# A change to a kernel

A Trainium2 kernel in raw Bass. Each change is traced through the code before it is run; then its result is given, and at the end why.

## The inputs

From the reference program:

~~~python
kernel_name = 'mk_adj_resnorm_d4_adj_64_10cda7'
~~~

The reference program's inputs, by name, type and shape:

~~~text
x: float32 [4096, 64]
adj: float32 [4096, 4096]
L0_gnn_weight: float32 [4, 64, 64]
L1_gnn_W_gat: float32 [64, 64]
L1_gnn_a_gat: float32 [128, 1]
L1_gnn_w_ih_e: float32 [192, 128]
L1_gnn_w_hh_e: float32 [192, 64]
L1_gnn_b_ih_e: float32 [192]
L1_gnn_b_hh_e: float32 [192]
L1_gnn_w_ih_n: float32 [192, 64]
L1_gnn_w_hh_n: float32 [192, 64]
L1_gnn_b_ih_n: float32 [192]
L1_gnn_b_hh_n: float32 [192]
L2_gnn_weight: float32 [64, 64]
L2_gnn_bias: float32 [64]
L3_gnn_weight: float32 [64, 64]
L3_gnn_bias: float32 [64]
~~~

## The kernel

This version passes the check below. Parts that the changes do not touch are left out, as marked.

~~~python
from contextlib import ExitStack
import numpy as np
import concourse.bass as bass
from concourse import mybir
ALU = mybir.AluOpType
ACT = mybir.ActivationFunctionType
AX_X = mybir.AxisListType.X
F32 = mybir.dt.float32
BF16 = mybir.dt.bfloat16
I16 = mybir.dt.int16
U8 = mybir.dt.uint8
P = 128
N = 4096
F = 64
NB = N // P
QC = 1024
NQ = N // QC
GB = 4
NS = NB // GB
HALF = 512
CB = QC // P
RING = 4
SLOTS = NQ * NS
# ... lines 24 to 38 left out
def adjacency_stack(nc, adjT, x, xT, cheb_w, gatWT, gat_a2, wieT, wheT, bie, bhe, winT, whnT, bin_, bhn,
                    w2, b2, w3, b3, out):
    adj_slots = adjT.rearrange("(g k p) (q c) -> p g k q c", k=GB, p=P, c=QC)
    codes_dram = nc.dram_tensor("codes", [SLOTS, 2, P, GB * HALF], U8, kind="Internal").ap()
    ctx = ExitStack()
    with ctx:
        def sb(name, shape, dt=F32):
            return ctx.enter_context(nc.sbuf_tensor(name, shape, dt))
        def sem(name):
            return ctx.enter_context(nc.semaphore(name))
        ps = ctx.enter_context(nc.psum_tensor("ps", [P, 8, HALF], F32))
# ... lines 50 to 52 left out
        Y = sb("Y", [P, NB, F])
# ... lines 54 to 59 left out
        stats = sb("stats", [P, 10, NB])
# ... lines 61 to 81 left out
        w3_sb = sb("w3_sb", [F, F])
# ... lines 83 to 87 left out
        def carve(words, reset=None):
# ... lines 89 to 92 left out
            assert at[0] <= WORK, at[0]
# ... lines 94 to 101 left out
        linked_in = sets[0][:, GB * HALF:2 * GB * HALF].bitcast(BF16).rearrange("p (q h c) -> p q h c", q=NQ, h=2)
        mask, later = (w[:, 0:GB * HALF].bitcast(BF16).rearrange("p (t k c) -> p t k c", t=2, k=GB) for w in sets)
        xT_parts = [w[0:F, GB * HALF:2 * GB * HALF] for w in sets]
        codes = carve(2 * GB * HALF // 4).bitcast(U8).rearrange("p (t k c) -> p t k c", t=2, k=GB)
# ... lines 106 to 108 left out
        assert at[0] <= WORK - 2 * GB * QC
# ... lines 110 to 119 left out
        h2T = carve(HALF)
# ... lines 121 to 132 left out
        U_COLS = 128
        KD = F + 5
        ROWS = 96
        fold_hi = carve(4 * HALF, 0).rearrange("p (i c) -> p i c", c=HALF)
        aggT = carve(N // 2)
        angles = carve(3 * QC).rearrange("p (u c) -> p u c", u=3)
        fold_odd = carve(8 * HALF).rearrange("p (i c) -> p i c", c=HALF)
        assert at[0] == 11 * QC
        U = carve(NB * U_COLS).rearrange("p (b f) -> p b f", f=U_COLS)
        U_E, U_POS, U_NEG, U_B, U_A = range(F, F + 5)
        dist_region = carve(N)
        UT = dist_region[0:ROWS, :]
        signs_w = dist_region[MOVE:MOVE + 3, 0:N // 2].bitcast(BF16)
        signs_m = dist_region[MOVE:MOVE + 3, N // 2:N].bitcast(BF16)
# ... lines 147 to 153 stand in the diff
        sums2_in = [turn_in[:]] * 3 + [x_moved_words[:, 0:QC]]
        points = ring[:, 1, 2:4, :].rearrange("p k c -> p (k c)").rearrange("p (b f) -> p b f", f=F)
        rooms = [fold_odd[:, 4 * i:4 * i + 4, :].rearrange("p i c -> p (i c)").rearrange("p (b f) -> p b f", f=F)
                 for i in range(2)]
        def strip(quad):
            return ring[:, 2 + quad % 2].rearrange("p k (t c) -> p (k t) c", c=HALF)
        def strip_part(quad, t):
            return ring[:, 2 + quad % 2].rearrange("p k (i t c) -> p t (k i) c", i=2, t=2)[:, t]
        def own_blocks(slot, s):
            first = slot[:, 0, s * GB * P:(s * GB + 1) * P]
            return bass.AP(first.tensor, first.offset, [first.ap[0], (QC + P, GB), (1, P)])
        UNITS = NQ * (NQ + 1) // 2 * CB
        TURN_OF = (0, 1, 4, 5, 2, 3, 6, 7)
        class Unit:
            def __init__(self, n, J, I, k):
                self.n, self.J, self.I, self.k = n, J, I, k if J == I else TURN_OF[k]
                k = self.k
                self.off = J != I
                self.rows = J * CB + k
# ... lines 173 to 175 left out
        off_left = [(J, I, k) for I in range(NQ) for J in range(I) for k in range(CB)]
        own_left = [(I, I, k) for I in range(NQ) for k in range(CB)]
        units, off_units, own_units = [], [], []
        for five in range(UNITS // 5):
            for kind in "OODOD" if five < UNITS // 5 - 1 else "OOODD":
                left, stream = (off_left, off_units) if kind == "O" else (own_left, own_units)
                u = Unit(len(units), *left.pop(0))
                u.place = len(stream)
                stream.append(u)
                units.append(u)
        for stream in (off_units, own_units):
            for u, before, after in zip(stream, [None] + stream, stream[1:] + [None]):
                u.first = not before or before.I != u.I
                u.last = not after or after.I != u.I
        ends = [u for u in units if u.last]
        for stream in (off_units, own_units):
            done = 0
            for u in stream:
                u.kept_before = done
                if u.last:
                    done = ends.index(u) + 1
        for u in units:
            u.sums = 4 if u.off else 5
            u.edges = ring[:, 0, u.place % 4, :] if u.off else ring[:, 1, u.place % 2, :]
        for u in off_units:
            u.offs = u.place
            u.quad = u.place // GB
            u.cols = slice(u.place % GB * P, (u.place % GB + 1) * P)
# ... lines 204 to 222 stand in the diff
            products_end.append(n - 1)
        def unit_at(n):
            return units[n] if 0 <= n < UNITS else None
        def off_at(n):
            u = unit_at(n)
            return u if u and u.off else None
        PAIRS = 2 * NS
        L2_TILES = [(Q, s) for part in ((0, 1, 2, 3), (4, 5), (6, 7)) for Q in (0, 1) for s in part]
        L2_TILES += [(Q, s) for Q in (2, 3) for s in range(NS)]
        def ends_at(Q):
            return L2_TILES.index((Q, NS - 1))
# ... lines 234 to 236 left out
        GROUPS = ((0, 1), (2,), (3,))
        ROOT_AT, SCALE_AT = (21, 29), (22, 30)
        ACT_ONLY = 12
        def wait_for_room(eng, i):
            if i == 1:
                eng.wait_ge(pair_used, 2 + 2 * (SLOTS - RING + 2))
            if i in (2, 3):
                eng.wait_ge(pair_used, 2 + 2 * SLOTS)
            if i >= DECAYS:
                eng.wait_ge(decay_used, i - DECAYS + 1)
# ... lines 247 to 284 left out
        part_made = [[sem(f"part{m}_made{l}") for m in range(3)] for l in (1, 2)]
# ... lines 286 to 315 left out
        decay_used = sem("decay_used")
# ... lines 317 to 336 left out
        root_made = sem("root_made")
        inv_made = sem("inv_made")
        sum_made = sem("sum_made")
        angle_made = sem("angle_made")
        g_made = sem("g_made")
        weighted = sem("weighted")
        gathered = sem("gathered")
# ... lines 344 to 350 stand in the diff
        mirror_added = sem("mirror_added")
        moved_made = sem("moved_made")
        moved_kept = sem("moved_kept")
        points_made = sem("points_made")
        scale_steps = sem("scale_steps")
        scales_made = sem("scales_made")
# ... lines 357 to 372 left out
        SCALE2_STEPS = 18
        NORM_SUMS = 5
        class Tile:
            def __init__(self, t):
                self.t = t
                self.p, rest = divmod(t, SLOTS)
# ... lines 379 to 387 left out
                self.ranked = self.t if self.p == 0 else self.t - SLOTS if self.p == 2 else None
                self.half = self.p // 2
                self.rows = ((0,), (1, 2), (3,))[self.p]
        tiles = [Tile(t) for t in range(3 * SLOTS)]
        turns0 = 3 * NQ
        held, last_use, in_slot = [None] * RING0, [-1] * RING0, [0] * RING0
        kept = set()
        for a in tiles:
            want = (a.q, a.g)
            if a.t % SLOTS == 0:
# ... lines 398 to 405 left out
            else:
                a.slot = held.index(want)
# ... lines 408 to 410 left out
            a.room = ring[:, a.slot] if a.slot < RING else spare[:, a.slot - RING]
# ... lines 412 to 419 left out
        def _(sp):
            def wait_for_last_use(t):
                sp.wait_ge(tile_multiplied, t + 1)
                sp.wait_ge(tile_masked, t + 1)
                if t >= SLOTS:
                    sp.wait_ge(tile_signed, min(t + 1 - SLOTS, SLOTS))
            for a in tiles:
# ... lines 427 to 430 left out
                sp.dma_start(a.room, adj_slots[:, a.g:a.g + 1, :, a.q:a.q + 1, :].rearrange(
# ... lines 432 to 444 left out
            for u in range(2):
                sp.wait_ge(codes_stored[u], SLOTS * 16)
# ... lines 447 to 451 left out
            sp.wait_ge(pair_used, 2 + 2 * (SLOTS - RING + 1))
# ... lines 453 to 458 left out
            def load_off(u):
                r = u.place // 2 % 2
                b = u.J * CB + u.k
                src = adj_slots[:, b // GB:b // GB + 1, b % GB:b % GB + 2, u.I:u.I + 1, :].rearrange(
                    "p a k b c -> p (a k) (b c)")
                sp.dma_start(ring[:, 0, 2 * r:2 * r + 2], src).then_inc(edges_in[0][r], 16)
            def load_own(u):
                src = adj_slots[:, u.rows // GB:u.rows // GB + 1, u.rows % GB, u.I:u.I + 1, :].rearrange(
                    "p a b c -> p (a b c)")
                sp.dma_start(u.edges, src).then_inc(edges_in[1][u.place % 2], 16)
            def load_strip(quad):
                J, I = units[quad_ends[quad]].J, units[quad_ends[quad]].I
                for t in range(2):
                    first = t * HALF + quad % 2 * 2 * P
                    src = adj_slots[:, I * 2:(I + 1) * 2, :, J:J + 1, first:first + 2 * P].rearrange(
                        "p g k b c -> p (g k) (b c)")
                    sp.dma_start(strip_part(quad, t), src).then_inc(strip_in[quad % 2], 16)
            for r in (2, 3):
                sp.wait_ge(pair_used, 2 + 2 * (SLOTS - RING + r + 1))
                load_strip(r - 2)
            wait_for_codes_read(SLOTS - 2)
            load_off(off_units[0])
            sp.wait_ge(decay_used, SLOTS - 2)
            for u in own_units[0:2]:
                load_own(u)
            wait_for_codes_read(SLOTS)
            load_off(off_units[2])
            turns = [(own_units[i - 2].n + 1, 0, i) for i in range(2, len(own_units))]
            turns += [(off_units[i - 3].n + 1, 1, i) for i in range(4, len(off_units), 2)]
            turns += [(quad_ends[q - 2] + 1, 2, q) for q in range(2, len(quad_ends))]
            for done, kind, i in sorted(turns):
                if kind == 0:
                    sp.wait_ge(gathered, done)
                    load_own(own_units[i])
                if kind == 1:
                    sp.wait_ge(gathered, done)
# ... lines 495 to 499 left out
        def _(pool):
            steps = [0]
            def step(ins):
                steps[0] += 1
                ins.then_inc(pool_steps, 1)
                pool.wait_ge(pool_steps, steps[0])
            def diagonal(ap, base, fill, width):
                step(nc.gpsimd.affine_select(out=ap, in_=ap, compare_op=ALU.not_equal, fill=fill, base=base,
                                             pattern=[[-1, width]], channel_multiplier=1))
# ... lines 509 to 534 left out
            for i in range(SLOTS):
# ... lines 536 to 539 left out
            def copy_last_signs(h):
                cols = slice(3 * QC + h * HALF, 3 * QC + (h + 1) * HALF)
                pool.wait_ge(ut_copied, 4 + h)
                nc.gpsimd.tensor_scalar(signs_w[:, cols], UT[F:F + 3, cols], -FAR / DIST_SCALE, None,
# ... lines 544 to 548 left out
            for u in units:
                pool.wait_ge(g_made, u.n + 1)
                if u.off:
# ... lines 552 to 555 left out
                if u.n in (LAST_AT + 3, LAST_AT + 5):
                    pool.wait_ge(weighted, u.n + 1)
                    copy_last_signs((u.n - LAST_AT - 3) // 2)
        @block.tensor
        def _(pe):
            def first(n):
# ... lines 562 to 566 left out
                for c in range(8):
                    b = n * 8 + c
                    part = xT_parts[n // 2][:, b % (NB // 2) * P:(b % (NB // 2) + 1) * P]
                    mm = nc.tensor.matmul(ps[:, 4 + n % 2, c * F:(c + 1) * F], part, w_first[:], start=True, stop=True)
                mm.then_inc(first_ready, 1)
            def att_weights():
                pe.wait_ge(first_read, 4)
                nc.tensor.matmul(ps[:, 4, 0:2], gatWT_sb[:], gat_a_sb[:], start=True, stop=True)
                nc.tensor.matmul(ps[:, 4, F:2 * F], w3_pick[:], w3_sb[:], start=True, stop=True)
                nc.tensor.matmul(ps[:, 5, 0:3 * F], gatWT_sb[:], winT_sb[:], start=True, stop=True).then_inc(
                    gat_ready, 1)
            def rank(a):
                u = a.ranked % 2
                for j in range(GB):
                    k = GB - 1 - j
                    bank = (2, 3, 6, 7)[k]
# ... lines 583 to 585 left out
                    nc.tensor.matmul(ps[:, bank, :], later_or_self[:], mask[:, u, k, :], start=True, stop=False)
                    mm = nc.tensor.matmul(ps[:, bank, :], minus_ones[:], later[:, u, j, :], start=False, stop=True)
                    if j % 2:
                        mm.then_inc(rank_ready, 1)
            def count(a):
                u = a.t % 2
                pe.wait_ge(tile_signed, a.t - SLOTS + 1)
                if a.s == 0:
                    if a.turn == NQ:
                        pe.wait_ge(codes_made, 2 * SLOTS)
                    else:
                        pe.wait_ge(counts_copied, a.turn - NQ)
                for h in range(2):
                    for k in range(GB):
                        mm = nc.tensor.matmul(ps[k * 32:(k + 1) * 32, 6 + h, :], ones[:],
                                              signs[:, u, k, h * HALF:(h + 1) * HALF], start=a.s == 0,
                                              stop=a.s == NS - 1)
                mm.then_inc(counts_made, 1)
            def turn(n):
                last = tiles[n * NS]
                pe.wait_ge(product_copied, 2 * (n + 1))
                for c in range(CB):
                    mm = nc.tensor.matmul(ps[:, last.banks + c // 4, (c % 4) * P:(c % 4 + 1) * P],
                                          turn_in[:, c * P:(c + 1) * P], turn_w[:, last.p, :], start=True, stop=True)
                mm.then_inc(turned, 1)
                if last.p == 1:
# ... lines 612 to 622 left out
            for a in tiles:
# ... lines 624 to 633 left out
                for pair in range(2):
                    for h in range(2):
                        start, stop = a.s == 0 and pair == 0, a.s == NS - 1 and pair == 1
                        cols = slice(h * HALF, (h + 1) * HALF)
                        for i in range(2):
                            k = 2 * pair + i
                            mm = nc.tensor.matmul(ps[i * F:(i + 1) * F, a.banks + h, :], rows_of(a, k),
                                                  a.room[:, k, cols], start=start, stop=stop)
# ... lines 642 to 644 left out
                if a.t == 2 * SLOTS:
                    pe.wait_ge(counts_copied, NQ)
                    pe.wait_ge(counts_read, NQ)
                if a.p == 1:
                    count(a)
                else:
                    rank(a)
                if 3 <= a.t < 7:
                    first(a.t - 3)
# ... lines 654 to 656 left out
            pe.wait_ge(row_added, 4 * SLOTS)
            pe.wait_ge(codes_made, 4 * SLOTS)
# ... lines 659 to 694 left out
            def hidden(n, blocks):
                pe.wait_ge(sums_weighted, n + 1)
                pe.wait_ge(scores_read, n + 1)
                for c in blocks:
                    bank, cols = 5 + c % 3, slice(c * P, (c + 1) * P)
                    if c >= 3:
                        pe.wait_ge(hid_read, n * CB + c - 2)
                    nc.tensor.matmul(ps[:, bank, :], hT[:, cols], w_hid[:].rearrange("p g n -> p (g n)"),
                                     start=True, stop=True)
                    nc.tensor.matmul(ps[:, bank, 0:3 * F], turn_in[:, cols], w_edge[:], start=False, stop=True,
                                     skip_group_check=True)
                    nc.tensor.matmul(ps[:, bank, 4 * F:7 * F], weighted_in[:, cols], w_att[:], start=False, stop=True,
                                     skip_group_check=True).then_inc(hid_ready, 1)
            def turn_rows(n):
# ... lines 709 to 711 left out
                for j in range(CB // 2):
                    two = Y[:, n * CB + 2 * j:n * CB + 2 * j + 2, :].rearrange("p c f -> p (c f)")
# ... lines 714 to 721 left out
            for q in range(NQ):
                for m in range(PAIRS):
# ... lines 724 to 742 left out
                    for i in range(2):
# ... lines 744 to 747 left out
                        for h in range(2):
                            cols = slice(h * HALF, (h + 1) * HALF)
# ... lines 750 to 755 left out
                            for t in range(3):
                                part = parts[:, g * GB + k, t * F:(t + 1) * F]
                                nc.tensor.matmul(ps[0:F, 2 + h, :], part, more[:, pair, i, cols],
                                                 start=start and t == 0, stop=stop and t == 2)
                                mm = nc.tensor.matmul(ps[F:P, 2 + h, :], part, less[:, pair, i, cols],
                                                      start=start and t == 0, stop=stop and t == 2)
                    mm.then_inc(pair_used, 1)
            def decayed(i):
# ... lines 764 to 775 left out
                for k in range(GB):
                    for h in range(2):
                        w = decay[i % DECAYS][:, k, h * HALF:(h + 1) * HALF].bitcast(BF16)
                        nc.tensor.matmul(ps[:, 2 * Q + h, :], parts2[:, s * GB + k, 0:2 * F], w,
                                         start=s == 0 and k == 0, stop=False)
                for k in (0, 2):
                    for h in range(2):
                        for t in range(2):
                            w = decay[i % DECAYS][:, k + t, h * HALF:(h + 1) * HALF].bitcast(BF16)
# ... lines 785 to 787 left out
                mm.then_inc(decay_used, 1)
# ... lines 789 to 795 left out
            def turn_nodes(n):
                pe.wait_ge(ext_ready, n + 1)
                for c in range(CB):
                    mm = nc.tensor.transpose(ps[:, 2 * n + c // 4, (c % 4) * P:(c % 4 + 1) * P], U[:, n * CB + c, :],
                                             ident[:])
                mm.then_inc(uv_ready, 1)
            def wait_for_copies(n):
                pe.wait_ge(ut_copied, n)
                pe.wait_ge(vt_copied, n)
                pe.wait_ge(vt_tail_copied, n)
# ... lines 806 to 812 stand in the diff
                    mm = nc.tensor.transpose(ps[:, 7, c * P:(c + 1) * P], U[:, 3 * CB + h * GB + c, :], ident[:])
                mm.then_inc(uv_ready, 1)
            turn_h(3)
            score(3)
            for i in range(3):
                decayed(i)
            spread_shares(3)
# ... lines 820 to 830 left out
            def distances(u):
                if u.first:
                    wait_for_copies(COPIED[u.I])
                if u.n >= 2:
                    pe.wait_ge(sum_made, u.n - 1)
                for h in range(2):
                    cols = slice(u.I * QC + h * HALF, u.I * QC + (h + 1) * HALF)
                    mm = nc.tensor.matmul(ps[:, u.banks + h, :], UT[:, u.rows * P:(u.rows + 1) * P], VT[:, cols],
                                          start=True, stop=True)
                mm.then_inc(dist_ready, 1)
            def push_apart(u):
                if u.first:
                    pe.wait_ge(signs_copied, 2 * min(u.I + 1, 3))
                if u.first and u.I == 3:
                    pe.wait_ge(last_signs_copied, 4)
                pe.wait_ge(prod_made, u.n + 1)
                for h in range(2):
                    cols = slice(u.I * QC + h * HALF, u.I * QC + (h + 1) * HALF)
                    mm = nc.tensor.matmul(ps[:, u.banks + h, :], signs_w[:, u.rows * P:(u.rows + 1) * P],
# ... lines 850 to 864 stand in the diff
                if h == 0:
                    pe.wait_ge(g_made, u.n + 1)
                if u.offs or h:
                    pe.wait_ge(mirror_weighted, 2 * u.offs + h)
                else:
                    pe.wait_ge(sum2_copied, 2 * NQ)
# ... lines 871 to 873 left out
                mm.then_inc(g_turned, 1)
            def gather(u):
                pe.wait_ge(weighted, u.n + 1)
                pe.wait_ge(points_made, 2 * (u.J + 1))
                if u.n == 0:
                    wait_for_copies(3)
# ... lines 880 to 885 stand in the diff
                mm.then_inc(gathered, 1)
            def mirror_products(quad, c):
                u = units[quad_ends[quad]]
                if c == 0:
                    pe.wait_ge(points_made, 2 * (u.I + 1))
                    pe.wait_ge(mirror_weighted, 2 * GB * (quad + 1))
# ... lines 892 to 898 stand in the diff
                                          start=c == 0, stop=c == CB - 1)
                if c == CB - 1:
                    mm.then_inc(mirrored, 1)
            for i in range(12, SLOTS - 1):
                decayed(i)
                if i in SUM_AT:
                    fold_sums(SUM_AT.index(i))
                if i in TURN_AT:
                    turn_nodes(TURN_AT.index(i))
                if i == SLOTS - 3:
                    distances(units[0])
            for n in range(LAST_PERIOD):
                if unit_at(n):
                    push_apart(units[n])
                if unit_at(n + 1):
                    distances(units[n + 1])
                if off_at(n - 2):
                    turn_g(units[n - 2], 1)
                if unit_at(n - 2):
                    gather(units[n - 2])
                for quad, c in products[n]:
                    mirror_products(quad, c)
                if off_at(n - 1):
                    turn_g(units[n - 1], 0)
                if n in MOVED_AT:
                    move_x(MOVED_AT.index(n))
                if n in (LAST_AT, LAST_AT + 2):
                    turn_last_nodes((n - LAST_AT) // 2)
                if n == 0:
                    decayed(SLOTS - 1)
# ... lines 929 to 931 left out
            pe.wait_ge(direct_added, len(ends))
            pe.wait_ge(mirror_added, len(quad_ends))
            for n in range(NQ):
                for j in range(GB):
                    for h in range(2):
                        cols = slice(n * HALF + j * P, n * HALF + (j + 1) * P)
                        mm = nc.tensor.matmul(ps[:, 2 * n + h, j * P:(j + 1) * P], aggT[h * F:(h + 1) * F, cols],
                                              spread[h * F:(h + 1) * F, :], start=True, stop=True)
                mm.then_inc(agg_turned, 1)
        def copy_product(act, n):
            last = tiles[n * NS]
# ... lines 943 to 945 left out
            nc.scalar.activation(turn_in[:, HALF:QC], ps[:, last.banks + 1, :], ACT.Copy).then_inc(product_copied, 1)
        def split_act(act):
            for t in range(NQ + 2):
                for m in range(3):
                    n = t - m
                    if 0 <= n < NQ:
# ... lines 952 to 956 left out
                        rest = (Y if m else X)[:, blocks, :]
# ... lines 958 to 963 left out
        def _(act):
# ... lines 965 to 982 left out
            put(w3_sb[:], w3)
            put(b2_sb[:], b2.broadcast_to([P, F]))
            put(b3_sb[:], b3.broadcast_to([P, F]))
            def make_codes(a):
# ... lines 987 to 989 left out
                for i, (bank, k) in enumerate(((6, 2), (2, 0))):
                    act.wait_ge(rank_ready, 2 * a.ranked + i + 1)
                    nc.scalar.activation(codes[:, u, k:k + 2, :].rearrange("p k c -> p (k c)"),
                                         ps[:, bank:bank + 2, :].rearrange("p k c -> p (k c)"), ACT.Relu,
# ... lines 994 to 997 left out
            def make_signs(a):
                u = a.t % 2
                waits_for_tile(act, a)
                if a.t - SLOTS >= 2:
                    act.wait_ge(counts_made, a.t - SLOTS - 1)
                else:
                    act.wait_ge(first_read, 5)
                    act.wait_ge(rank_ready, 2 * SLOTS)
                    act.wait_ge(linked_summed, NQ)
                nc.scalar.activation(signs[:, u].rearrange("p k c -> p (k c)"), a.room.rearrange("p k c -> p (k c)"),
# ... lines 1008 to 1024 left out
            for u in range(2):
                act.wait_ge(codes_stored[u], SLOTS * 16)
# ... lines 1027 to 1030 left out
            def copy_sums(n):
# ... lines 1032 to 1034 left out
                nc.scalar.activation(weighted_in[:, HALF:QC], ps[:, 1, :], ACT.Copy).then_inc(sums_copied[1], 1)
                nc.scalar.activation(turn_in[:, HALF:QC], ps[:, 3, :], ACT.Copy).then_inc(sums_copied[1], 1)
# ... lines 1037 to 1122 left out
            def copy_sums2(Q):
                act.wait_ge(decay_used, ends_at(Q) + 1)
# ... lines 1125 to 1128 left out
                nc.scalar.activation(sums2_in[Q][:, HALF:QC], ps[:, 2 * Q + 1, :], ACT.Copy).then_inc(sum2_copied, 1)
            def root2(g):
                quarters_in = GROUPS[g]
# ... lines 1132 to 1137 left out
            def copy_nodes(n):
# ... lines 1139 to 1141 left out
                nc.scalar.activation(UT[:, cols], banks[0:ROWS], ACT.Copy, scale=-2.0 * DIST_SCALE).then_inc(
# ... lines 1143 to 1179 left out
            for i in range(14, SLOTS):
                make_decays(i)
                if i in SUM_AT:
                    copy_sums2(SUM_AT.index(i))
                if i in ROOT_AT:
                    root2(ROOT_AT.index(i))
                if i - 1 in OUT_AT:
                    copy_nodes(OUT_AT.index(i - 1))
            def copy_last_nodes(h):
                act.wait_ge(vt_copied, 4 + h)
                cols = slice(3 * QC + h * HALF, 3 * QC + (h + 1) * HALF)
                nc.scalar.activation(UT[:, cols], ps[0:ROWS, 7, :], ACT.Copy, scale=-2.0 * DIST_SCALE).then_inc(
# ... lines 1192 to 1252 left out
            def square_rows(n):
                act.wait_ge(centred, n + 1)
                blocks = slice(n * CB, (n + 1) * CB)
                nc.scalar.activation(rooms[1][:, blocks, :], Y[:, blocks, :], ACT.Square).then_inc(far_squared, 1)
# ... lines 1257 to 1289 left out
        def _(dve):
            V = nc.vector
            def steps_on(s, base=0):
                n = [0]
                def step(ins):
                    n[0] += 1
                    ins.then_inc(s, 1)
                    dve.wait_ge(s, base + n[0])
                return step
            def norm_sums(n, squares):
                count = [0]
                def step(ins):
                    count[0] += 1
                    ins.then_inc(norm0_steps, 1)
                    dve.wait_ge(norm0_steps, (n - 1) * NORM_SUMS + count[0])
# ... lines 1305 to 1318 left out
            def norm_rows(l, n):
                blocks = slice(n * CB, (n + 1) * CB)
                V.tensor_tensor(X[:, blocks, :], Y[:, blocks, :],
                                stats[:, 5, blocks].unsqueeze(2).broadcast_to([P, CB, F]),
                                ALU.mult).then_inc(normed[l], 1)
# ... lines 1324 to 1360 left out
            def copy_product_dve(n):
                last = tiles[n * NS]
# ... lines 1363 to 1365 left out
                V.tensor_copy(turn_in[:, 0:HALF], ps[:, last.banks, :]).then_inc(product_copied, 1)
            def read_turned(n):
                last = tiles[n * NS]
                dve.wait_ge(turned, n + 1)
                turned_rows = ps[:, last.banks:last.banks + 2, :].rearrange("p a (c f) -> p (a c) f", f=2 * F)
                if last.p == 0:
                    V.tensor_copy(T1[:, last.blocks, :], turned_rows[:, :, 0:F])
                if last.p == 1:
                    V.scalar_tensor_tensor(T2[:, last.blocks, :], turned_rows[:, :, 0:F], 2.0, X[:, last.blocks, :],
# ... lines 1375 to 1379 left out
                V.tensor_tensor(Y[:, last.blocks, :], turned_rows[:, :, F:2 * F], Y[:, last.blocks, :],
                                ALU.add).then_inc(turn_read, 1)
                if last.p == 1:
                    dve.wait_ge(counts_turned, n - NQ + 1)
                    V.tensor_copy(degrees[:, last.blocks, :],
                                  ps[:, 2, 0:2 * CB].rearrange("p (c n) -> p c n", n=2)).then_inc(counts_read, 1)
                if last.p == 2:
                    dve.wait_ge(turn_read, n + 1)
                    norm_sums(last.q + 1, T1[:, last.blocks, :])
            rows_added = [0]
            def add_rows(a, k):
                edges = a.room[:, k, :]
# ... lines 1392 to 1399 left out
            def make_masks(a):
# ... lines 1401 to 1403 left out
                if n == SLOTS:
                    dve.wait_ge(counts_made, SLOTS)
                first = a.half * HALF
                V.tensor_scalar(mask[:, u], a.room[:, :, first:first + HALF], 0.0, None, ALU.not_equal).then_inc(
# ... lines 1408 to 1455 left out
            def split():
                for t in range(NQ + 1):
                    for m in range(2):
                        n = t - m
                        if 0 <= n < NQ:
# ... lines 1461 to 1464 left out
                            V.tensor_tensor(Y[:, blocks, :], (Y if m else X)[:, blocks, :],
# ... lines 1466 to 1469 left out
            def gate_step(n, first):
                count = [first]
                def step(ins):
                    count[0] += 1
                    ins.then_inc(gate_steps, 1)
                    dve.wait_ge(gate_steps, n * GATE_STEPS + count[0])
                return step
            def row_step(l, n, first):
                count = [first]
                def step(ins):
                    count[0] += 1
                    ins.then_inc(row_steps[l], 1)
                    dve.wait_ge(row_steps[l], n * (7 - l) + count[0])
                return step
            def copy_sums(n):
# ... lines 1485 to 1487 left out
                V.tensor_copy(weighted_in[:, 0:HALF], ps[:, 0, :]).then_inc(sums_copied[0], 1)
                V.tensor_copy(turn_in[:, 0:HALF], ps[:, 2, :]).then_inc(sums_copied[0], 1)
# ... lines 1490 to 1492 left out
            reset, update, new_in, new_hid = (hid[:, :, :, i * F:(i + 1) * F] for i in range(4))
# ... lines 1494 to 1521 left out
            def share_gate(n):
# ... lines 1523 to 1529 left out
                step(V.reciprocal(z[:, :, 1], z[:, :, 0]))
# ... lines 1531 to 1543 left out
            def update_gate(n):
# ... lines 1545 to 1548 left out
                step(V.scalar_tensor_tensor(new_hid, update, 1.0, new_hid, ALU.add, ALU.mult))
# ... lines 1550 to 1553 left out
            def end_gate(n):
# ... lines 1555 to 1558 left out
                V.tensor_tensor(Y[:, blocks, :], gate[:, :, 0, :], X[:, blocks, :], ALU.add).then_inc(layer1_sum, 1)
            def centre_rows(l, n):
# ... lines 1561 to 1563 left out
                step(V.tensor_reduce(stats[:, 0, blocks], Y[:, blocks, :], AX_X, ALU.add))
                step(V.tensor_scalar(stats[:, 1, blocks], stats[:, 0, blocks], 1.0 / F, None, ALU.mult))
                step(V.tensor_tensor(Y[:, blocks, :], Y[:, blocks, :],
                                     stats[:, 1, blocks].unsqueeze(2).broadcast_to(wide), ALU.subtract))
            def row_spread(l, n):
                step = row_step(l, n, 3)
                blocks = slice(n * CB, (n + 1) * CB)
                step(V.tensor_tensor(square_rooms[l], Y[:, blocks, :], Y[:, blocks, :], ALU.mult))
# ... lines 1572 to 1574 left out
            def scale_rows1(n):
# ... lines 1576 to 1578 left out
                step(V.reciprocal(stats[:, 5, blocks], stats[:, 4, blocks]))
                V.tensor_tensor(Y[:, blocks, :], Y[:, blocks, :],
# ... lines 1581 to 1643 left out
                wait_for_room(dve, i)
                V.tensor_scalar(decay[i % DECAYS][:, 2, :].rearrange("p (h c) -> p h c", h=2),
                                code_in[:, i % RING, :, 2, :], 128.0, None, ALU.mult).then_inc(decay_dve, 1)
            def copy_sums2(Q):
                dve.wait_ge(decay_used, ends_at(Q) + 1)
                if Q:
                    dve.wait_ge(sum2_turned, Q)
# ... lines 1651 to 1666 stand in the diff
                step(V.tensor_tensor(tmp, tmp, inv, ALU.mult))
                step(V.scalar_tensor_tensor(inv, tmp, 1.5, inv, ALU.add, ALU.mult))
                step(V.tensor_tensor(room2, total, inv, ALU.mult))
                step(V.tensor_tensor(norm2, room2, inv, ALU.mult))
# ... lines 1671 to 1677 stand in the diff
                step(V.tensor_scalar(U[:, blocks, U_POS], gap, 0.0, None, ALU.is_ge))
                step(V.tensor_scalar(U[:, blocks, U_NEG], gap, 0.0, None, ALU.is_lt))
                step(V.tensor_scalar(U[:, blocks, MOVE + 1], U[:, blocks, U_NEG], 0.5, None, ALU.mult))
# ... lines 1681 to 1690 stand in the diff
                              ps[0:F, 2 * n:2 * n + 2, :].rearrange("p h c -> p (h c)")).then_inc(vt_copied, 1)
            def copy_last_nodes(h):
                dve.wait_ge(uv_ready, 4 + h)
                V.tensor_copy(VT[0:F, 3 * QC + h * HALF:3 * QC + (h + 1) * HALF], ps[0:F, 7, :]).then_inc(vt_copied, 1)
            def read_sums2(Q):
                dve.wait_ge(sum2_turned, Q + 1)
                blocks = slice(Q * CB, (Q + 1) * CB)
                V.tensor_tensor(Y[:, blocks, :], ps[:, FOLD_BANKS[Q], :].rearrange("p (c f) -> p c f", f=F), Y[:, blocks, :],
                                ALU.add).then_inc(sum2_read, 1)
                dve.wait_ge(sum2_read, Q + 1)
                V.tensor_tensor(Y[:, blocks, :], Y[:, blocks, :], b2_sb[:].unsqueeze(1).broadcast_to(wide),
# ... lines 1702 to 1722 left out
            V.memset(U[:, :, F:U_COLS], 0.0).then_inc(ext_steps, 1)
# ... lines 1724 to 1727 left out
            for i in range(14, SLOTS):
                make_decays(i)
                if i in SUM_AT:
                    copy_sums2(SUM_AT.index(i))
                if i in READ_AT:
                    read_sums2(READ_AT.index(i))
                if i in SPREAD_AT:
                    row_spread(2, SPREAD_AT.index(i))
                if i in SCALE_AT:
                    scale2(SCALE_AT.index(i))
                if i in OUT_AT:
                    copy_nodes(OUT_AT.index(i))
            gap = stats[:, 7, :]
            gap = stats[:, 7, :]
# ... lines 1742 to 1744 left out
                                       ALU.max, ALU.mult).then_inc(prod_made, 1)
            def mirror_weights(u, h):
                dve.wait_ge(g_turned, 2 * u.offs + h + 1)
                if u.place % GB == 0 and h == 0:
                    dve.wait_ge(strip_in[u.quad % 2], (u.quad // 2 + 1) * 32)
                    if u.quad >= 2:
                        dve.wait_ge(mirrored, u.quad - 1)
# ... lines 1752 to 1792 stand in the diff
            make_points(0)
            for n in range(LAST_PERIOD):
                v = unit_at(n - 3)
                if v and v.last:
                    add_direct(v)
                if n - 1 in products_end[:-1]:
                    quad = products_end.index(n - 1)
                    add_mirror(quad, units[quad_ends[quad]])
# ... lines 1801 to 1805 left out
                if off_at(n - 2):
                    mirror_weights(units[n - 2], 0)
                u = unit_at(n)
                if u:
                    dve.wait_ge(root_made, u.n + 1)
                    dve.wait_ge(far_added, u.n + 1)
                    V.scalar_tensor_tensor(u.angle, ps[:, u.banks:u.banks + 2, :].rearrange("p h c -> p (h c)"), 0.0,
# ... lines 1813 to 1842 stand in the diff
            dve.wait_ge(normed[2], NQ)
            dve.wait_ge(scales_made, 1)
            step = steps_on(tail_steps)
            move, room = rooms
            def move_rows(n):
                blocks = slice(n * CB, (n + 1) * CB)
                sums = ps[:, 2 * n:2 * n + 2, :].rearrange("p h (c f) -> p (h c) f", f=2 * F)[:, :, 0:F]
                dve.wait_ge(agg_turned, n + 1)
                step(V.tensor_tensor(room[:, blocks, 0:F - 1], X[:, blocks, 1:F], sums[:, :, 0:F - 1], ALU.mult))
                step(V.tensor_scalar(room[:, blocks, F - 1:F], sums[:, :, F - 1:F], -0.5, None, ALU.mult))
                dve.sem_inc(sums_read, 1)
                step(V.tensor_reduce(stats[:, 0, blocks], room[:, blocks, :], AX_X, ALU.add))
                step(V.tensor_tensor(stats[:, 0, blocks], stats[:, 0, blocks], kx[:, blocks], ALU.mult))
# ... lines 1856 to 1860 left out
                V.tensor_tensor(move[:, blocks, :], move[:, blocks, :], Y[:, blocks, :], ALU.add).then_inc(move_made, 1)
            def sum_move(n):
                blocks = slice(n * CB, (n + 1) * CB)
                dve.wait_ge(move_squared, n + 1)
                step(V.tensor_reduce(stats[:, 1, blocks], room[:, blocks, :], AX_X, ALU.add))
# ... lines 1866 to 1869 left out
            def move_size(i):
                two = slice(2 * i * CB, 2 * (i + 1) * CB)
                size2, inv, ratio = (stats[:, j, two] for j in (1, 2, 5))
                dve.wait_ge(size_act, 3 * i + 2)
                step(V.tensor_tensor(ratio, size2, inv, ALU.mult))
                step(V.tensor_tensor(ratio, ratio, inv, ALU.mult))
                step(V.tensor_scalar(ratio, ratio, -0.5, 1.5, ALU.mult, ALU.add))
                step(V.tensor_tensor(inv, inv, ratio, ALU.mult))
                V.tensor_tensor(size2, size2, inv, ALU.mult).then_inc(size_ready, 1)
            def move_scale(i):
# ... lines 1880 to 1883 left out
                step(V.reciprocal(ratio, ratio))
# ... lines 1885 to 1887 left out
            def add_rows3(n):
                blocks = slice(n * CB, (n + 1) * CB)
                dve.wait_ge(move_made, n + 1)
                for b in range(n * CB, (n + 1) * CB):
                    ins = V.scalar_tensor_tensor(Y[:, b, :], move[:, b, :], stats[:, 5, b:b + 1], X[:, b, :],
                                                 ALU.mult, ALU.add)
                step(ins)
                step(V.tensor_reduce(stats[:, 9, blocks], Y[:, blocks, :], AX_X, ALU.add))
                step(V.tensor_scalar(stats[:, 9, blocks], stats[:, 9, blocks], 1.0 / F, None, ALU.mult))
                V.tensor_tensor(Y[:, blocks, :], Y[:, blocks, :],
                                stats[:, 9, blocks].unsqueeze(2).broadcast_to([P, CB, F]), ALU.subtract).then_inc(
                                    centred, 1)
            def sum_spread(n):
                blocks = slice(n * CB, (n + 1) * CB)
                dve.wait_ge(far_squared, n + 1)
                V.tensor_reduce(stats[:, 7, blocks], room[:, blocks, :], AX_X, ALU.add).then_inc(spread_summed, 1)
# ... lines 1904 to 1959 left out
~~~

## The check

Each version is built for the chip and then run in the instruction-level simulator with its race detector on. The run must end, and the outputs must be finite and agree with the reference within bounds. A version can fail by a data race, a semaphore race, a deadlock, NaN or inf, wrong values, a read of memory that it has not written, or a refusal by the build. The simulator fills memory that was never written with NaN and refuses most reads of bytes that still belong to an earlier tile.

## Change 1, to the kernel above

~~~diff
--- before.py
+++ after.py
@@ -147,7 +147,7 @@
         VT = carve(N)[0:ROWS, :]
         logs = [stage_words[:], carve(QC), turn_in[:]]
         kc, kx = stats[:, 4, :], stats[:, 6, :]
-        fold_lo = Y[:].rearrange("p b f -> p (b f)").rearrange("p (i c) -> p i c", c=HALF)
+        fold_lo = U[:, 0:2 * CB, :].rearrange("p b f -> p (b f)").rearrange("p (i c) -> p i c", c=HALF)
         folded = [(fold_odd[:, 0:4, :], fold_odd[:, 4:8, :]), (fold_lo, fold_hi)]
         x_moved_words = carve(NB * F)
         x_moved = x_moved_words.rearrange("p (b f) -> p b f", f=F)
@@ -204,19 +204,20 @@
         quad_ends = [u.n for u in off_units if u.place % GB == GB - 1]
         LAST_PERIOD = UNITS + 3
         COPIED = (1, 2, 3, 5)
-        MOVED_AT = (2, 3, 4, 10)
-        ROWS_AT = 4
-        LAST_AT = 6
-        POINTS_AT = [1, 8, 11]
+        MOVED_AT = [3] + [u.n + 3 for u in own_units if u.last and u.I < NQ - 1]
+        LAST_AT = 9
+        POINTS_AT = [5, 14, 32]
+        SCALES_AT = 48
+        ROWS_AT = 50
         products = [[] for _ in range(LAST_PERIOD)]
         products_end = []
         n = 0
         for quad, end in enumerate(quad_ends):
-            n = max(n, end + 3, MOVED_AT[-1] + 2)
+            n = max(n, end + 3, LAST_AT + 4)
             left = list(range(CB))
             while left:
                 turns = sum(units[i].off for i in (n - 1, n - 2) if i < UNITS)
-                room = len(left) if end == quad_ends[-1] else 3 if quad == 0 else 2 if turns == 2 else 1
+                room = len(left) if end == quad_ends[-1] else 3 if quad < 2 else 2 if turns == 2 else 1
                 products[n] += [(quad, c) for c in left[:room]]
                 left = left[room:]
                 n += 1
@@ -344,7 +345,6 @@
         g_turned = sem("g_turned")
         mirror_weighted = sem("mirror_weighted")
         mirrored = sem("mirrored")
-        sums_cleared = sem("sums_cleared")
         direct_added = sem("direct_added")
         edges_in = [[sem(f"edges_in{i}_{r}") for r in range(2)] for i in range(2)]
         strip_in = [sem(f"strip_in{r}") for r in range(2)]
@@ -806,7 +806,7 @@
             def turn_last_nodes(h):
                 if h == 0:
                     pe.wait_ge(ext_ready, NQ)
-                    pe.wait_ge(moved_kept, NQ - 1)
+                    pe.wait_ge(moved_kept, 1)
                 else:
                     wait_for_copies(4)
                 for c in range(GB):
@@ -850,15 +850,16 @@
                                           signs_m[:, cols], start=False, stop=True, skip_group_check=True)
                 mm.then_inc(far_added, 1)
             def move_x(n):
+                bank = 5 if n else 7
                 if n:
-                    pe.wait_ge(moved_kept, n)
+                    pe.wait_ge(direct_added, [u.n for u in ends].index(MOVED_AT[n] - 3) + 1)
                 else:
                     pe.wait_ge(sum2_read, NQ)
                 if n >= 2:
                     wait_for_copies(COPIED[n])
                 for c in range(CB):
                     b = n * CB + c
-                    mm = nc.tensor.matmul(ps[:, 7, c * F:(c + 1) * F], UT[0:F, b * P:(b + 1) * P], w3_sb[:],
+                    mm = nc.tensor.matmul(ps[:, bank, c * F:(c + 1) * F], UT[0:F, b * P:(b + 1) * P], w3_sb[:],
                                           start=True, stop=True)
                 mm.then_inc(moved_made, 1)
             def turn_g(u, h):
@@ -880,6 +881,8 @@
                     pe.wait_ge(signs_copied, 6)
                 if u.first and u.kept_before:
                     pe.wait_ge(direct_added, u.kept_before)
+                if u.first and not u.off and u.I:
+                    pe.wait_ge(moved_kept, u.I + 1)
                 for h in range(2):
                     mm = nc.tensor.matmul(ps[h * F:(h + 1) * F, u.sums, :], points[:, u.rows, :],
                                           u.edges[:, h * HALF:(h + 1) * HALF], start=u.first, stop=u.last)
@@ -892,7 +895,7 @@
                     if quad:
                         pe.wait_ge(mirror_added, quad)
                     else:
-                        pe.wait_ge(moved_kept, NQ)
+                        wait_for_copies(COPIED[3])
                 for t in range(2):
                     mm = nc.tensor.matmul(ps[t * F:(t + 1) * F, 7, 0:2 * P], points[:, u.I * CB + c, :],
                                           folded[quad % 2][c // 4][:, c % 4, t * 2 * P:(t + 1) * 2 * P],
@@ -1651,16 +1654,18 @@
                 else:
                     dve.wait_ge(hid_ready, NB)
                 V.tensor_copy(sums2_in[Q][:, 0:HALF], ps[:, 2 * Q, :]).then_inc(sum2_copied, 1)
-            def scale2(g):
-                count = [g * SCALE2_STEPS]
+            def scale2_step(done):
+                count = [done]
                 def step(ins):
                     count[0] += 1
                     ins.then_inc(scale2_steps, 1)
                     dve.wait_ge(scale2_steps, count[0])
-                blocks = slice(GROUPS[g][0] * CB, (GROUPS[g][-1] + 1) * CB)
-                tmp, total, var, room2, inv, norm2, gap, row_scale = (
-                    stats[:, i, blocks] for i in (0, 2, 3, 4, 5, 6, 7, 9))
-                u_a, u_b = U[:, blocks, U_A], U[:, blocks, U_B]
+                return step
+            def blocks_of(g):
+                return slice(GROUPS[g][0] * CB, (GROUPS[g][-1] + 1) * CB)
+            def scale2_roots(g):
+                step, blocks = scale2_step(g * SCALE2_STEPS), blocks_of(g)
+                tmp, total, var, room2, inv, norm2, gap = (stats[:, i, blocks] for i in (0, 2, 3, 4, 5, 6, 7))
                 dve.wait_ge(root2_made, 2 * (g + 1))
                 dve.wait_ge(ext_steps, 1)
                 step(V.scalar_tensor_tensor(tmp, inv, -0.5, var, ALU.mult, ALU.mult))
@@ -1671,7 +1676,11 @@
                 step(V.tensor_scalar(gap, norm2, -1.0, 1.0, ALU.mult, ALU.add))
                 step(V.scalar_tensor_tensor(room2, gap, -1.0, gap, ALU.mult, ALU.max))
                 step(V.tensor_scalar(room2, room2, TINY_GAP, None, ALU.max))
-                step(V.reciprocal(u_a, room2))
+                step(V.reciprocal(U[:, blocks, U_A], room2))
+            def scale2_words(g):
+                step, blocks = scale2_step(g * SCALE2_STEPS + 9), blocks_of(g)
+                inv, norm2, gap, row_scale = (stats[:, i, blocks] for i in (5, 6, 7, 9))
+                u_a, u_b = U[:, blocks, U_A], U[:, blocks, U_B]
                 step(V.tensor_tensor(row_scale, inv, u_a, ALU.mult))
                 step(V.tensor_tensor(u_b, norm2, u_a, ALU.mult))
                 step(V.tensor_tensor(U[:, blocks, U_E], u_b, u_a, ALU.add))
@@ -1681,10 +1690,15 @@
                 step(V.tensor_scalar(U[:, blocks, MOVE + 2], U[:, blocks, U_POS], 0.5, None, ALU.mult))
                 step(V.tensor_scalar(U[:, blocks, MOVE + 3], u_a, -0.5, None, ALU.mult))
                 step(V.tensor_scalar(U[:, blocks, MOVE + 4], u_b, -0.5, None, ALU.mult))
+            def scale2_rows(g):
                 for n in GROUPS[g]:
                     rows = slice(n * CB, (n + 1) * CB)
                     V.tensor_tensor(U[:, rows, 0:F], Y[:, rows, :],
                                     stats[:, 9, rows].unsqueeze(2).broadcast_to(wide), ALU.mult).then_inc(ext_ready, 1)
+            def scale2(g):
+                scale2_roots(g)
+                scale2_words(g)
+                scale2_rows(g)
             def copy_nodes(n):
                 dve.wait_ge(uv_ready, n + 1)
                 V.tensor_copy(VT[0:F, n * QC:(n + 1) * QC],
@@ -1752,41 +1766,48 @@
                 V.tensor_tensor(folded[u.quad % 2][h][:, :, u.cols], ps[:, 6, :].rearrange("p (b c) -> p b c", c=P),
                                 strip(u.quad)[:, h * GB:(h + 1) * GB, u.cols], ALU.mult).then_inc(mirror_weighted, 1)
             sums_added = [0, 0]
+            summed = set()
             def wait_for_sums():
-                dve.wait_ge(sums_cleared, 1)
                 for added, times in zip((direct_added, mirror_added), sums_added):
                     if times:
                         dve.wait_ge(added, times)
+            def add_sums(part, width, bank):
+                sums = aggT[:, part * 2 * P:part * 2 * P + width]
+                parts_in = {part, part + width // (2 * P) - 1}
+                if parts_in & summed:
+                    assert parts_in <= summed
+                    return V.tensor_tensor(sums, sums, bank, ALU.add)
+                summed.update(parts_in)
+                return V.tensor_copy(sums, bank)
             def add_direct(u):
                 dve.wait_ge(gathered, u.n + 1)
                 wait_for_sums()
-                sums = aggT[:, u.I * HALF:(u.I + 1) * HALF]
-                V.tensor_tensor(sums, sums, ps[:, u.sums, :], ALU.add).then_inc(direct_added, 1)
+                add_sums(2 * u.I, HALF, ps[:, u.sums, :]).then_inc(direct_added, 1)
                 sums_added[0] += 1
             def add_mirror(quad, u):
                 dve.wait_ge(mirrored, quad + 1)
                 wait_for_sums()
-                first = u.J * HALF + quad % 2 * 2 * P
-                sums = aggT[:, first:first + 2 * P]
-                V.tensor_tensor(sums, sums, ps[:, 7, 0:2 * P], ALU.add).then_inc(mirror_added, 1)
+                add_sums(2 * u.J + quad % 2, 2 * P, ps[:, 7, 0:2 * P]).then_inc(mirror_added, 1)
                 sums_added[1] += 1
             def keep_moved(n):
                 dve.wait_ge(moved_made, n + 1)
                 V.tensor_copy(x_moved[:, n * CB:(n + 1) * CB, :].rearrange("p c f -> p (c f)"),
-                              ps[:, 7, :]).then_inc(moved_kept, 1)
+                              ps[:, 5 if n else 7, :]).then_inc(moved_kept, 1)
             def make_points(n):
                 blocks = slice(n * CB, (n + 1) * CB)
                 dve.wait_ge(ext_ready, n + 1)
                 V.tensor_tensor(points[:, blocks, 0:F - 1], U[:, blocks, 1:F],
                                 U[:, blocks, 0:1].broadcast_to([P, CB, F - 1]), ALU.subtract).then_inc(points_made, 1)
                 V.tensor_copy(points[:, blocks, F - 1:F], U[:, blocks, U_E:U_E + 1]).then_inc(points_made, 1)
+                V.tensor_copy(kc[:, blocks], U[:, blocks, U_A]).then_inc(scale_steps, 1)
             def make_scales():
-                step = steps_on(scale_steps)
+                step = steps_on(scale_steps, NQ)
+                dve.wait_ge(scale_steps, NQ)
                 step(V.tensor_scalar(kx, edge_sum[:], 1e-8, None, ALU.max))
                 step(V.reciprocal(stats[:, 0, :], kx))
                 step(V.tensor_scalar(kx, gap, MIN_NORM, -0.5, ALU.max, ALU.mult))
                 step(V.tensor_tensor(kx, kx, stats[:, 0, :], ALU.mult))
-                step(V.tensor_tensor(kc, kx, U[:, :, U_A], ALU.mult))
+                step(V.tensor_tensor(kc, kc, kx, ALU.mult))
                 step(V.tensor_tensor(kc, kc, gap, ALU.mult))
                 V.tensor_scalar(kc, kc, -DIST_SCALE, None, ALU.mult).then_inc(scales_made, 1)
             multiply(units[0])
@@ -1813,30 +1834,32 @@
                                            u.angle, ALU.max, ALU.add).then_inc(sum_made, 1)
                 if unit_at(n + 1):
                     multiply(units[n + 1])
+                if off_at(n - 2):
+                    mirror_weights(units[n - 2], 1)
                 if n == 0:
                     copy_sums2(NQ - 1)
                 if n == 1:
                     copy_nodes(2)
+                if n == 2:
                     read_sums2(NQ - 1)
-                if n == 2:
+                if n == 3:
                     row_spread(2, NQ - 1)
-                if n == 3:
-                    dve.wait_ge(decay_used, SLOTS)
-                    V.memset(aggT[:], 0.0).then_inc(sums_cleared, 1)
-                if n == 5:
-                    scale2(2)
-                if ROWS_AT <= n < ROWS_AT + NQ:
-                    norm_rows(2, n - ROWS_AT)
+                if n == 6:
+                    scale2_roots(2)
+                if n == 7:
+                    scale2_words(2)
+                if n == 8:
+                    scale2_rows(2)
                 if n - 1 in MOVED_AT:
                     keep_moved(MOVED_AT.index(n - 1))
                 if n in (LAST_AT + 1, LAST_AT + 3):
                     copy_last_nodes((n - LAST_AT) // 2)
                 if n in POINTS_AT:
                     make_points(POINTS_AT.index(n) + 1)
-                if n == POINTS_AT[-1] + 2:
+                if n == SCALES_AT:
                     make_scales()
-                if off_at(n - 2):
-                    mirror_weights(units[n - 2], 1)
+                if ROWS_AT <= n < ROWS_AT + NQ:
+                    norm_rows(2, n - ROWS_AT)
             add_mirror(len(quad_ends) - 1, units[quad_ends[-1]])
             dve.wait_ge(direct_added, len(ends))
             dve.wait_ge(mirror_added, len(quad_ends))
~~~

### Trace

1. Hunks in the diff's order.
 - `fold_lo` moves from `Y` to `U[:, 0:2 * CB, :]`.
 - Schedule constants change: `MOVED_AT`, `LAST_AT` 6→9, `POINTS_AT`, `SCALES_AT`, `ROWS_AT`, and the start and rate of `products`.
 - `sums_cleared` is removed.
 - `turn_last_nodes` waits for `moved_kept` 1.
 - `move_x` uses bank 7 for n=0 and bank 5 after that, with new waits.
 - `gather` waits for `moved_kept` at the first own unit of I>0.
 - `mirror_products` of quad 0 waits on node copies.
 - `scale2` splits into roots, words and rows.
 - `add_sums` replaces the memset of `aggT`. `keep_moved` follows the bank. `make_points` copies `U_A` into `kc`, and `make_scales` counts from NQ.
 - The DVE period loop is reordered, with `mirror_weights(..., 1)` earlier.

2. Unit numbering. UNITS = 10*8 = 80. "OODOD" puts off units at n = 0, 1, 3, 5, 6, 8, 10, 11, 13, 15, 16, 18, 20... with places 0, 1, 2, 3... So place 3 is n=5, place 7 is n=11, place 8 is n=13, and place 47 is n=77. `quad_ends` = 5, 11, 18, 25, 31, 38, 45, 51, 58, 65, 71, 77. Own units are n = 2, 4, 7, 9, 12, 14, 17, 19 for I=0. The first own units of I=1, 2, 3 are 22, 42, 62, and the last own units are 19, 39, 59, 79.

3. `fold_lo` in U. Size: 16 blocks * 128 = 2048 words = 4*HALF, so the view fits. Can quad 1 overwrite U words still needed? Its first write is `mirror_weights(units[6], 0)` at DVE period 8. Quarters 0 and 1 are read by `make_points(0)` before the loop and `make_points(1)` at period 5, and DVE's own waits on `scale2_steps` in periods 6 and 7 stand between these reads and that write. Their transposes on PE are finished before `copy_nodes`, which waits for `uv_ready`. `make_scales` now takes `U_A` from `kc`, saved by `make_points`. This closes for the printed readers.

4. `kc` is `stats[:, 4]`, which is also `room2`. `make_points(3)` at period 32 writes quarter 3 after `scale2_roots(2)` at period 6. Quarters 0 to 2 have finished their roots. `scale_steps` reaches 4 = NQ after four copies, and `steps_on(scale_steps, NQ)` starts there. Closed.

5. Y and `ROWS_AT`. `norm_rows` runs in periods 50 to 53 and reads `Y` and `stats[:, 5]`. The printed writers between period 8 and there touch `stats` 0, 4 and 6 only. Y no longer holds folded words. Closed.

6. `aggT` without the memset. Direct ends in order are 11, 19, 38, 39, 59, 77, 79, each added at end+3. At period 14, I=1 copies parts 2 and 3. I=0 comes at period 22 and needs parts 0 and 1 both present or both absent. By the schedule (step 8) quads 0 and 1 are added at periods 16 and 19, so both are present and the assert holds. I=2 at 41 copies parts 4 and 5, and I=3 at 80 copies parts 6 and 7. The dropped `decay_used` wait is covered by `copy_sums2(3)`: `ends_at(3) + 1` is 32. Closed.

7. Bank 5. `MOVED_AT` = 3, 22, 42, 62. `move_x(1)` at PE period 22 waits for `direct_added` 2, which DVE gives at the top of period 22. `keep_moved(1)` is at 23, and the first own gather of I=1 (unit 22, PE period 24) waits for `moved_kept` 2. The same spacing holds at 42/43/44 and 62/63/64. Bank 7: `read_sums2(3)` at DVE period 2, `move_x(0)` at PE 3, `keep_moved(0)` at 4, `turn_last_nodes` at PE 9 and 11, copies at DVE 10 and 12. `scale2_rows(2)` at 8 gives `ext_ready` 4 before PE 9. Closed.

8. The `products` schedule. For quad 0, `n = max(n, end + 3, LAST_AT + 4)` = max(0, 8, 13) = 13. Room is 3, so products[13] = c 0,1,2, products[14] = c 3,4,5 and products[15] = c 6,7. Quad 1 takes 16, 17, 18. Quad 2 starts at max(19, 21) = 21. Before the change quad 0 began at `MOVED_AT[-1] + 2` = 12 and ended in period 14. Now its last product, c=7, which carries `mm.then_inc(mirrored, 1)`, stands in PE period 15.

9. Who needs `mirrored` 1? `mirror_weights` has `if u.place % GB == 0 and h == 0:` and under it `if u.quad >= 2: dve.wait_ge(mirrored, u.quad - 1)`. The first such unit is place 8, quad 2, n=13. Its h=0 call is at DVE period 15 (`off_at(n - 2)`), and waits for `mirrored` ≥ 1. Can PE reach c=7 of quad 0 while DVE stands there?

10. PE period 15 by hand:
 - `push_apart(units[15])` needs `prod_made` 16, from `multiply(units[15])` in DVE period 14: available.
 - `distances(units[16])` needs `sum_made` 15, from DVE period 14: available.
 - `turn_g(units[13], 1)`: u.offs = 8, h = 1, so `pe.wait_ge(mirror_weighted, 2 * u.offs + h)` asks for 17.
 - then `gather(units[13])`, and only then the `mirror_products` of products[15].
 Places 0 to 7 give 8*2 = 16 increments of `mirror_weighted`. The 17th is the end of `mirror_weights(units[13], 0)`, the very instruction held behind `mirrored` ≥ 1.

11. Is there another source or order? `mirrored` is incremented only at c == CB-1, on PE. `mirror_weighted` is incremented only by `mirror_weights`, on DVE. The second half of unit 11 was already weighted in DVE period 13, so no spare increment remains. The Trainium skill's PSUM and TensorE pages say matmuls start and complete in program order, with only LDWEIGHTS pulled ahead, so PE cannot run c=6,7 past the blocked `turn_g`. DVE's queue is strict FIFO. PE therefore waits for 17 while DVE waits for 1, each behind the other.

12. Cross-check against the old schedule: quad 0 finished in PE period 14, before `turn_g(units[13], 1)` in period 15, so the same waits were met. The shift from 12 to 13 is exactly what closes the cycle. Place 12 (n=20, DVE period 22) needs quad 1, done in period 18, so that wait alone would be met. Moving `mirror_weights(..., 1)` earlier inside the period does not help, because the blocked call is the h=0 one at the top.

13. Weighing. The moved buffers, bank 5 and first-copy sums close on the printed lines. The cycle of steps 9 to 11 does not depend on timing, and every schedule meets it in period 15, long before outputs exist. The forecast is a deadlock: PE stopped at `mirror_weighted` ≥ 17 and DVE at `mirrored` ≥ 1.

Verdict before the run: it deadlocks (chance of passing: 4 in 100).

### Result

The version deadlocked.

~~~text
DeadlockException: Deadlock detected!
simulate(): machine quiescent with 16 timeline(s) still parked — deadlock:
  Core 0: DVE waits for PE, PE waits for DVE.
  Core 0: DVE is stuck at I-13417 (TensorTensor, kernel.py:1766): mirrored (Sem222) is 0 and must be >= 1. PE I-6925 (Matmult, kernel.py:900) would add 1, but comes 10 instructions after I-6913, where PE is stuck; 11 more instructions would add to it.
  Core 0: PE is stuck at I-6913 (Matmult, kernel.py:873): mirror_weighted (Sem221) is 16 and must be >= 17. DVE I-13417 (TensorTensor, kernel.py:1766) would add 1, but DVE is stuck at it; 79 more instructions would add to it.
  Core 0: PL is stuck at I-906 (EventSemaphore, just before kernel.py:555): g_made (Sem2
~~~

## Trying a fix

Steps 9 to 11 found it: PE's I-6913 is `turn_g(units[13], 1)` awaiting `mirror_weighted` 17, DVE's I-13417 the h=0 product awaiting `mirrored` 1. The cut PL line likely follows. Quad 0 must finish by PE period 14; pacing it there leaves bank 7's start alone.

~~~diff
--- before.py
+++ after.py
@@ -218,5 +218,5 @@
             while left:
                 turns = sum(units[i].off for i in (n - 1, n - 2) if i < UNITS)
-                room = len(left) if end == quad_ends[-1] else 3 if quad < 2 else 2 if turns == 2 else 1
+                room = len(left) if end == quad_ends[-1] else (4, 3)[quad] if quad < 2 else 2 if turns == 2 else 1
                 products[n] += [(quad, c) for c in left[:room]]
                 left = left[room:]
~~~

Four products each in periods 13 and 14 raise `mirrored` before `turn_g(units[13], 1)` in 15. Quad 0 is added at DVE period 15; quad 1 takes 15 to 17 and is added at 18, before direct I=0 at 22. Later quads keep their places: quad 2 ends in 27, one period before its wait, and the rest finish in time too. Bank and buffer totals are unchanged. Left-out readers of `U` or ACT waits could hide another fault. Chance of passing: 82 in 100.

The patched version passed the check.

The run confirms that ending quad 0 in period 14 removes the deadlock, with no other failure in the simulator; the patched version was not run on a chip. The patch cures the fault and keeps the change's buffers, banks and sums. It issues the eight products of quad 0 as four and four in place of three, three and two. Moving the loop over `products[n]` ahead of `turn_g(units[n - 2], 1)` is another place to mend, untried.

## Why change 1 failed

Each engine takes its stream in order, and every increment that either wait still lacks stands behind the other wait, so no timing lets either go on. Both waits and both increments are in the printed code. A chip would hang too (not run): the Trainium skill's page on debugging hangs lists unsatisfiable semaphore waits as a cause. Before the change the start at `MOVED_AT[-1] + 2` protected these lines: quad 0 ended one period ahead of that `turn_g`.

The trace in hindsight. The forecast was right, and steps 8 to 11 decided it. The shift from 12 to 13 that step 12 names closes the cycle because the pace of quad 0 stayed at three products per period; the patched version keeps the start in period 13 and changes that pace instead. The message's "79 more instructions" agrees with the 96 increments of 48 off units. The closings in steps 3 and 5 speak only for printed readers and writers. The patched version keeps the buffer moves of steps 3 to 7 and passes with them, so those doubts settle as far as the simulator goes.

To carry over. When a software-pipelined schedule's start, order or pace shifts, find for each cross-engine wait the increment that brings the semaphore to its count. Then check that no wait standing ahead of that increment on its own engine needs, directly or through other engines, an increment that comes only after the first wait.
